# A change to a kernel

A Trainium2 kernel in raw Bass. Each change is traced through the code before it is run; then its result is given, and at the end why.

## The inputs

From the reference program:

~~~python
kernel_name = 'mk_xattn_seq_d2_seqx_r8_d2d27d'
~~~

The reference program's inputs, by name, type and shape:

~~~text
x: float32 [4, 256, 256]
ctx_2048: float32 [4, 512, 256]
mask_BxS2_bf1: bool [4, 512]
L0_xattn_ln1_w: float32 [256]
L0_xattn_ln1_b: float32 [256]
L0_xattn_q_w: float32 [256, 256]
L0_xattn_q_b: float32 [256]
L0_xattn_k_w: float32 [256, 256]
L0_xattn_k_b: float32 [256]
L0_xattn_v_w: float32 [256, 256]
L0_xattn_v_b: float32 [256]
L0_xattn_cproj_w: float32 [256, 256]
L0_xattn_cproj_b: float32 [256]
L0_xattn_ln2_w: float32 [256]
L0_xattn_ln2_b: float32 [256]
L0_xattn_fc_w: float32 [256, 1024]
L0_xattn_fc_b: float32 [1024]
L0_xattn_proj_w: float32 [1024, 256]
L0_xattn_proj_b: float32 [256]
L1_xattn_w_q: float32 [256, 256]
L1_xattn_w_k: float32 [256, 256]
L1_xattn_w_v: float32 [256, 256]
L1_xattn_w_o: float32 [256, 256]
L1_xattn_alpha: float32 []
~~~

## The kernel

This version passes the check below. Parts that the changes do not touch are left out, as marked.

~~~python
from contextlib import ExitStack
import concourse.bass as bass
from concourse import mybir
F32 = mybir.dt.float32
F32R = mybir.dt.float32r
BF16 = mybir.dt.bfloat16
U8 = mybir.dt.uint8
ACT = mybir.ActivationFunctionType
ALU = mybir.AluOpType
AX = mybir.AxisListType
P = 128
B, LQ, D = 4, 256, 256
LK = 512
# ... lines 14 to 19 stand in the diff
FC = INNER // P
GH = 4
NG = H // GH
HC = P // HD
SLOTS = 8
VW = HD + 1
TERMS_Q = (0, 0, 1, 0, 1, 2)
TERMS_K = (0, 1, 0, 2, 1, 0)
ROW_MASK = len(TERMS_Q) * HD
ROW_MAX = ROW_MASK + 1
ROWS = ROW_MAX + 3 * GH
MASKED = 2.0 ** 126
# ... lines 32 to 47 stand in the diff
def build(nc, x, ctx, mask, ln1_w, ln1_b, q_w, q_b, k_w, k_b, v_w, v_b, cproj_w, cproj_b, ln2_w, ln2_b,
          fc_w, fc_b, proj_w, proj_b, l1_q, l1_k, l1_v, l1_o, alpha, out):
    with ExitStack() as stack:
        def sb(name, shape, dt=F32):
            return stack.enter_context(nc.sbuf_tensor(name, shape, dt))
        def ps(name, shape):
            return stack.enter_context(nc.psum_tensor(name, shape, F32))
        def sem(name):
            return stack.enter_context(nc.semaphore(name))
# ... lines 57 to 75 left out
        cb = sb("cb", [P, D])
# ... lines 77 to 93 left out
        vals = sb("vals", [P, TK, H, VW])
# ... lines 95 to 101 left out
        h = sb("h", [P, TQ, D])
        ln2 = sb("ln2", [P, TQ, 9])
        z2 = sb("z2", [P, TQ, D])
        pcx = sb("pcx", [P, TK, D])
        pc = pair("pc", [P, TK, D])
# ... lines 107 to 116 stand in the diff
        gT = [t[:, TK + DC:TK + 2 * DC, :] for t in y]
        def raw(s, j, half):
# ... lines 119 to 122 left out
        raw_p = probs[:, 1, 2:4, :, :].rearrange("p c k n -> p (c k) n")
        s1 = ps("s1", [P, 2, 512])
        s2 = ps("s2", [P, 2, 512])
        om = ps("om", [P, 512])
        pre_ps = ps("pre_ps", [P, 512])
        post_ps = ps("post_ps", [P, 2, 512])
        om_rows = om[:, LQ:LQ + LQ // 2].bitcast(BF16)
        vec_in, bc_in = sem("vec_in"), sem("bc_in")
# ... lines 131 to 137 stand in the diff
        dve_const = sem("dve_const")
        vec_ps, vec_done = sem("vec_ps"), sem("vec_done")
        bq_ps, bq_done, prep_ps, prep_done = sem("bq_ps"), sem("bq_done"), sem("prep_ps"), sem("prep_done")
        w_hi, w_lo = sem("w_hi"), sem("w_lo")
        wp_done, prep_step = sem("wp_done"), sem("prep_step")
        ln1_step, z1_done = sem("ln1_step"), sem("z1_done")
        rstd1, rstd2 = sem("rstd1"), sem("rstd2")
        pre_full, pre_free, pre_hi = sem("pre_full"), sem("pre_free"), sem("pre_hi")
        mask_done, row_done = sem("mask_done"), sem("row_done")
        qr_done, qm_done, q_parts = sem("qr_done"), sem("qm_done"), sem("q_parts")
        kh_done, kr_done, km_done, k_parts = (
            sem("kh_done"), sem("kr_done"), sem("km_done"), sem("k_parts"))
        stacked = [sem("stacked0"), sem("stacked1")]
        s1_full, s1_free = sem("s1_full"), sem("s1_free")
        s2_full, s2_free = sem("s2_full"), sem("s2_free")
        max_step, max_split, rows_ps, rows_in = sem("max_step"), sem("max_split"), sem("rows_ps"), sem("rows_in")
        pv_done, o_done = sem("pv_done"), sem("o_done")
        post_full = [sem("post_full0"), sem("post_full1")]
        post_free = [sem("post_free0"), sem("post_free1")]
# ... lines 157 to 163 stand in the diff
                eng.wait_ge(s, n)
        def await_alone(eng, s, n):
            await_(eng, s, n)
            if not isinstance(n, int):
                eng.nop(nofuse=True)
        def post_use(b, n):
            return n % 2, POST_USES // 2 * b + n // 2 + 1
# ... lines 171 to 177 left out
        def run(eng, iteration, prologue, epilogue):
            prologue()
            iteration(0, True, False)
            with eng.Fori(1, B - 1) as b:
# ... lines 182 to 187 stand in the diff
                await_alone(sp, pre_full, PRE_USES * (b - 1) + 1)
                sp.dma_start(xz[:], x[b].rearrange("(p t) d -> p t d", t=TQ)).then_inc(x_in, 16)
                await_alone(sp, row_done, b)
                sp.dma_start(mask_u[:], mask[b:b + 1, :].partition_broadcast(P) if isinstance(b, int)
# ... lines 192 to 201 stand in the diff
                await_alone(sp, q_parts, b + 1)
                for i, part in enumerate(TERMS_Q):
                    sp.dma_start(q_stack[i * HD:(i + 1) * HD, heads, :], qp[:, part, c, :]).then_inc(stacked[c], 16)
                await_alone(sp, row_done, b + 1)
                sp.dma_start(k_stack[ROW_MASK:ROW_MASK + 1, heads, :],
                             mask_row[0:1, :].unsqueeze(1).to_broadcast([1, HC, LK])).then_inc(stacked[c], 16)
                await_alone(sp, k_parts, 2 * b + c + 1)
                for i, part in enumerate(TERMS_K):
                    sp.dma_start(k_stack[i * HD:(i + 1) * HD, heads, :], kp[:, part, c, :]).then_inc(stacked[c], 16)
            def prologue():
                load_pre(0)
                sp.dma_start(raw_q, q_w.rearrange("(c p) n -> p c n", p=P)).then_inc(wq_in, 16)
                row = 0
                for v in (v_b, ln1_w, ln1_b, ln2_w, ln2_b, fc_b):
                    n = v.shape[0] // P
                    sp.dma_start(vec_rows[row:row + n, :], v.rearrange("(r p) -> r p", p=P)).then_inc(vec_in, 16)
                    row += n
                for i, v in enumerate((q_b, k_b)):
                    sp.dma_start(qk_rows[:, i, :], v.rearrange("(o n) -> o n", o=1)).then_inc(vec_in, 16)
                sp.dma_start(raw_k, k_w.rearrange("(c p) n -> p c n", p=P)).then_inc(wk_in, 16)
                sp.dma_start(raw_v, v_w.rearrange("(c p) n -> p c n", p=P)).then_inc(wv_in, 16)
                for r, w in zip(raw_l1, (l1_q, l1_k, l1_v, l1_o)):
                    sp.dma_start(r, w.rearrange("(c p) n -> p c n", p=P)).then_inc(l1_in, 16)
                sp.dma_start(raw_c, cproj_w.rearrange("(c p) n -> p c n", p=P)).then_inc(wc_in, 16)
                sp.dma_start(raw_f, fc_w.rearrange("(c p) n -> p c n", p=P)).then_inc(wf_in, 16)
                sp.dma_start(raw_p, proj_w.rearrange("(c p) n -> p c n", p=P)).then_inc(wp_in, 16)
                sp.dma_start(cb[:], cproj_b.rearrange("(o n) -> o n", o=1).partition_broadcast(P)).then_inc(bc_in, 16)
                sp.dma_start(pb[:], proj_b.rearrange("(o n) -> o n", o=1).partition_broadcast(P)).then_inc(bc_in, 16)
                sp.dma_start(alpha_c[:], alpha.partition_broadcast(P)).then_inc(bc_in, 16)
                sp.wait_ge(consts, 2)
                for g in range(NG):
# ... lines 233 to 254 stand in the diff
            def product(o, w, wi, v, vi, n, start=True, stop=True):
                for k in range(n):
# ... lines 257 to 260 left out
            def pre(b, n):
                await_(pe, pre_free, PRE_USES * b + n)
                if n == U_ZT:
                    pe.wait_ge(z1_done, b + 1)
                    for c in range(DC):
                        for t in range(TQ):
                            mm = pe.transpose(pre_ps[:, c * LQ + t * P:c * LQ + (t + 1) * P], xz[:, t, chunk(c)], ident[:])
                elif n < U_Q:
                    c = n - U_CT
                    pe.wait_ge(cx_in, 16 * (b + 1))
                    for k in range(TK):
                        mm = pe.transpose(pre_ps[:, chunk(k)], cx[:, k, chunk(c)], ident[:])
                elif n == U_Q:
                    for c in range(DC):
                        mm = product(pre_ps[:, c * LQ:(c + 1) * LQ], wq, lambda w, k: w[:, k, chunk(c)],
                                     zT, lambda v, k: v[:, k, :], DC)
                elif n < U_V:
                    c = n - U_K
                    mm = product(pre_ps[:], wk, lambda w, k: w[:, k, chunk(c)],
                                 cT, lambda v, k: v[:, k, :], DC)
                else:
                    for i in range(2):
                        t = 2 * (n - U_V) + i
                        mm = product(pre_ps[:, i * D:(i + 1) * D], cT, lambda v, k: v[:, k, chunk(t)],
                                     wv, lambda w, k: w[:, k, :], DC)
                mm.then_inc(pre_full, 1)
            def max_tile(b, g, s):
                hd, t = g * GH + s // 2, s % 2
                if s == 0:
                    pe.wait_ge(stacked[g // 2], 16 * STACK_DMAS * (b + 1))
                n = NS * b + SLOTS * g + s
                await_(pe, s1_free, n - 1)
                pe.matmul(s1[:, s % 2, :], q_stack[0:ROW_MAX, hd, chunk(t)], k_stack[0:ROW_MAX, hd, :],
                          start=True, stop=True).then_inc(s1_full, 1)
            def max_rows(b, g):
                pe.wait_ge(max_split, NG * b + g + 1)
                await_(pe, o_done, NG * b + g - 1)
                for t in range(TQ):
                    mm = pe.transpose(om_rows[0:ROWS, chunk(t)], max_cols[:, t, :], ident_b[:])
                mm.then_inc(rows_ps, 1)
            def exp_tile(b, g, s):
                hd = g * GH + s // 2
                if s == 0:
                    pe.wait_ge(rows_in, NG * b + g + 1)
                n = NS * b + SLOTS * g + s
                await_(pe, s2_free, n - 1)
                for i in range(2):
                    k = 2 * (s % 2) + i
                    mm = pe.matmul(s2[:, s % 2, i * LQ:(i + 1) * LQ], k_stack[:, hd, chunk(k)], q_stack[:, hd, :],
                                   start=True, stop=True)
                mm.then_inc(s2_full, 1)
            def pv(b, g, k):
                if k == 0:
                    await_(pe, s2_free, NS * b + SLOTS * (g + 1))
                    pe.wait_ge(pre_free, PRE_USES * (b + 1))
                for j in range(GH):
                    mm = pe.matmul(om[32 * j:32 * j + VW, 0:LQ], vals[:, k, g * GH + j, :], probs[:, g % 2, j, k, :],
                                   start=k == 0, stop=k == TK - 1)
                if k == TK - 1:
                    mm.then_inc(pv_done, 1)
# ... lines 321 to 331 stand in the diff
                    c = int(step[2])
                    pe.wait_ge(pcx_in, 16 * (b + 1))
                    o = open_(W_CT + c)
                    for k in range(TK):
                        mm = pe.transpose(o[:, chunk(k)], pcx[:, k, chunk(c)], ident[:])
                    fill(mm, W_CT + c)
                elif step == "OT":
                    pe.wait_ge(o_done, NG * (b + 1))
# ... lines 340 to 418 left out
            def prologue():
# ... lines 420 to 469 left out
                pe.wait_ge(w_lo, 6)
# ... lines 471 to 494 stand in the diff
                for step in POST_AT.values():
                    post(B - 1, step)
            run(pe, iteration, prologue, epilogue)
        @block.scalar
        def _(act):
            def pre(b, n):
# ... lines 501 to 504 left out
                elif n == U_Q:
                    await_(act, stacked[0], 16 * STACK_DMAS * b)
                    await_(act, stacked[1], 16 * STACK_DMAS * b)
                    await_(act, q_parts, b)
# ... lines 509 to 527 left out
            def rows(b, g):
                act.wait_ge(rows_ps, NG * b + g + 1)
                act.activation(q_stack[ROW_MASK:ROWS, g * GH:(g + 1) * GH, :],
                               om_rows[ROW_MASK:ROWS, :].unsqueeze(1).to_broadcast([ROWS - ROW_MASK, GH, LQ]),
                               ACT.Copy).then_inc(rows_in, 1)
            def exp(b, g, s):
                if s == 0:
                    await_(act, pv_done, NG * b + g - 1)
                act.wait_ge(s2_full, NS * b + SLOTS * g + s + 1)
                k = 2 * (s % 2)
                act.activation(probs[:, g % 2, s // 2, k:k + 2, :],
                               s2[:, s % 2, :].rearrange("p (k n) -> p k n", k=2), ACT.Exp).then_inc(s2_free, 1)
            def o_out(b, g):
                act.wait_ge(pv_done, NG * b + g + 1)
                act.activation(oT[:, g, :], om[:, 0:LQ], ACT.Copy).then_inc(o_done, 1)
            def post(b, step):
                def full(n):
                    bank, count = post_use(b, n)
                    act.wait_ge(post_full[bank], count)
# ... lines 547 to 549 left out
                if step in ("CT0", "CT1"):
                    c = int(step[2])
                    act.activation(pT[0][:, c, :], full(W_CT + c), ACT.Copy).then_inc(post_hi, 1)
                elif step in ("NT", "ZT", "HT"):
                    high(aT[0][:], {"NT": W_NT, "ZT": W_ZT, "HT": W_HT}[step])
                elif step[0] == "F":
                    i = int(step[1])
                    ps_ = full(W_F + i)
# ... lines 558 to 564 stand in the diff
                    high(gT[0], W_G)
                elif step in ("S0", "S1"):
                    t = int(step[1])
                    ps_ = full(W_S + t)
                    act.wait_ge(max1, 2 * b + t + 1)
                    act.wait_ge(cx_split, 2 * b + 2)
                    act.activation(prob1[:, t, :], ps_, ACT.Exp, bias=stat1[:, 0, t:t + 1],
                                   accum_out=stat1[:, 1, t:t + 1]).then_inc(post_free[(W_S + t) % 2], 1)
                elif step in ("PT0", "PT1"):
                    i = int(step[2])
# ... lines 575 to 580 stand in the diff
                act.wait_ge(wq_in, 16)
                for k in range(DC):
                    a = act.activation(parts_of(wq[0][:, k, :]), by_head(raw_q[:, k, :]), ACT.Copy, scale=lnq[:, k:k + 1])
# ... lines 584 to 597 left out
                act.activation(wa[0][:].rearrange("p c n -> p (c n)"), s2[:, 0, :], ACT.Copy, scale=L1_SCALE).then_inc(w_hi, 1)
# ... lines 599 to 601 left out
                act.activation(wo[0][:].rearrange("p c n -> p (c n)"), s1[:, 0, :], ACT.Copy).then_inc(w_hi, 1)
                act.wait_ge(wf_in, 16)
                for k in range(DC):
# ... lines 605 to 630 stand in the diff
            def layer_norm(src, st, z, step, rstd, b, done):
                for t in range(TQ):
                    i = dve.bn_stats(st[:, t, 0:6], src[:, t, :])
                i.then_inc(step, 1)
                await_alone(dve, step, 3 * b + 1)
# ... lines 636 to 639 left out
                dve.tensor_scalar(st[:, :, 8], st[:, :, 7], EPS, None, ALU.add).then_inc(step, 1)
# ... lines 641 to 647 left out
            def take_mask(b):
                dve.wait_ge(mask_in, 16 * (b + 1))
                dve.tensor_copy(mask_f[:].rearrange("q (k p) -> q k p", k=TK),
                                mask_u[:].rearrange("q (p k) -> q k p", k=TK)).then_inc(mask_done, 1)
            def pre(b, n):
                if n < U_Q:
                    i = PRE_SPLITS.index(n)
                    dve.wait_ge(pre_hi, len(PRE_SPLITS) * b + i + 1)
                    j = 0 if n == U_ZT else n - U_CT
                    dst, hi = [t[:].rearrange("p c n -> p (c n)") if n == U_ZT else t[:, j, :]
                               for t in ((zT[1], zT[0]) if n == U_ZT else (cT[1], cT[0]))]
                    dve.tensor_tensor(dst, pre_ps[:], hi.bitcast(F32), ALU.subtract).then_inc(pre_free, 1)
                elif n == U_Q:
                    dve.wait_ge(pre_free, PRE_USES * b + U_Q + 1)
                    dve.tensor_tensor(qf[:], qf[:], qp[:, 0, :, :], ALU.subtract).then_inc(qr_done, 1)
                elif n < U_V:
                    c = n - U_K
                    dve.wait_ge(pre_full, PRE_USES * b + n + 1)
                    dve.wait_ge(mask_done, b + 1)
                    await_(dve, k_parts, 2 * b + c)
                    dve.scalar_tensor_tensor(kf[:], pre_ps[:], bk[:, c:c + 1], mask_f[:], ALU.add, ALU.mult)\
                       .then_inc(pre_free, 1)
                    dve.wait_ge(pre_free, PRE_USES * b + n + 1)
                    dve.wait_ge(kh_done, 2 * b + c + 1)
                    dve.tensor_tensor(kf[:], kf[:], kp[:, 0, c, :], ALU.subtract).then_inc(kr_done, 1)
            def take_max(b, g, s):
                dve.wait_ge(s1_full, NS * b + SLOTS * g + s + 1)
                dve.tensor_reduce(neg_max[:, g % 2, s % 2, s // 2:s // 2 + 1], s1[:, s % 2, :], AX.X, ALU.max,
                                  negate=True).then_inc(s1_free, 1)
            def split_max(b, g):
                step = 3 * (NG * b + g)
                part = [max_cols[:, :, ROW_MAX + i:ROWS:3] for i in range(3)]
                neg = neg_max[:, g % 2, :, :]
                dve.wait_ge(s1_free, NS * b + SLOTS * (g + 1))
                await_(dve, rows_ps, NG * b + g)
                dve.tensor_copy(part[0], neg).then_inc(max_step, 1)
                dve.wait_ge(max_step, step + 1)
                dve.tensor_tensor(max_rest[:], neg, part[0], ALU.subtract).then_inc(max_step, 1)
                dve.wait_ge(max_step, step + 2)
                dve.tensor_copy(part[1], max_rest[:]).then_inc(max_step, 1)
                dve.wait_ge(max_step, step + 3)
                dve.tensor_tensor(part[2], max_rest[:], part[1], ALU.subtract).then_inc(max_split, 1)
            def post(b, step):
                def full(n):
                    bank, count = post_use(b, n)
                    dve.wait_ge(post_full[bank], count)
                    return post_ps[:, bank, :]
                def low(dst, hi, n):
                    dve.wait_ge(post_hi, len(POST_SPLITS) * b + POST_SPLITS.index(n) + 1)
                    dve.tensor_tensor(dst, post_ps[:, n % 2, :].rearrange("p (c n) -> p c n", c=dst.shape[1]),
                                      hi.bitcast(F32), ALU.subtract).then_inc(post_free[n % 2], 1)
# ... lines 699 to 701 left out
                elif step == "OT":
                    for t in range(TQ):
                        o = full(W_OT + t).rearrange("p (h e) -> p h e", h=H)
                        dve.reciprocal(rden[:, t, :], o[:, :, HD]).then_inc(rden_done, 1)
                        dve.wait_ge(rden_done, 2 * b + t + 1)
                        dve.tensor_tensor(z2[:, t, :].rearrange("p (h d) -> p h d", h=H), o[:, :, 0:HD],
                                          rden[:, t, :].unsqueeze(2).to_broadcast([P, H, HD]), ALU.mult)\
                           .then_inc(post_free[(W_OT + t) % 2], 1)
                elif step in ("NT", "ZT", "HT"):
                    low(aT[1][:], aT[0][:], {"NT": W_NT, "ZT": W_ZT, "HT": W_HT}[step])
                elif step == "CP":
                    o = full(W_CP)
                    dve.wait_ge(xb_done, b + 1)
# ... lines 715 to 721 stand in the diff
                    dve.wait_ge(hb_done, b + 1)
                    dve.tensor_tensor(h[:].rearrange("p t n -> p (t n)"), o, h[:].rearrange("p t n -> p (t n)"), ALU.add)\
                       .then_inc(post_free[W_PJ % 2], 1)
                elif step == "G":
                    low(gT[1], gT[0], W_G)
                elif step in ("S0", "S1"):
                    t = int(step[1])
                    dve.tensor_reduce(stat1[:, 0, t:t + 1], full(W_S + t), AX.X, ALU.max, negate=True).then_inc(max1, 1)
                elif step in ("PT0", "PT1"):
                    i = int(step[2])
                    low(p1T[1][:, 2 * i:2 * i + 2, :], p1T[0][:, 2 * i:2 * i + 2, :], W_PT + i)
                elif step == "PC":
                    low(mixT[1], mixT[0], W_PC)
# ... lines 735 to 741 stand in the diff
                    dve.wait_ge(d_step, 2 * b + 2)
                    o = full(W_DL)
                    for t in range(TQ):
# ... lines 745 to 750 stand in the diff
            def prologue():
# ... lines 752 to 759 stand in the diff
                dve.tensor_copy(vecs[:], s2[:, 0, 0:VECS]).then_inc(vec_done, 1)
                dve.wait_ge(vec_done, 1)
                dve.tensor_scalar(lnq[:], vecs[:, V_LN1W:V_LN1W + DC], Q_SCALE, None, ALU.mult).then_inc(vec_done, 1)
                pre(0, U_ZT)
# ... lines 764 to 783 left out
                dve.tensor_scalar(bq[:], s2[:, 1, D:D + DC], Q_SCALE, None, ALU.mult).then_inc(bq_done, 1)
                dve.tensor_copy(bk[:], s2[:, 1, D + DC:D + 2 * DC]).then_inc(bq_done, 1)
# ... lines 786 to 790 left out
                dve.scalar_tensor_tensor(wa[1][:].rearrange("p c n -> p (c n)"), s2[:, 0, :], L1_SCALE,
                                         wa[0][:].rearrange("p c n -> p (c n)").bitcast(F32), ALU.mult, ALU.subtract)\
                   .then_inc(w_lo, 1)
                dve.wait_ge(prep_ps, 2)
# ... lines 795 to 801 stand in the diff
                            wo[0][:].rearrange("p c n -> p (c n)"), 6)
                dve.wait_ge(w_hi, 7)
                for k in range(DC):
                    i = dve.scalar_tensor_tensor(wf[1][:, k, :], raw_f[:, k, :], vecs[:, V_LN2W + k:V_LN2W + k + 1],
                                                 wf[0][:, k, :].bitcast(F32), ALU.mult, ALU.subtract)
                i.then_inc(w_lo, 1)
# ... lines 808 to 835 stand in the diff
            def rstd(st, step, b, done):
                pool.wait_ge(step, 3 * b + 3)
                pool.tensor_tensor(st[:, :, 8], st[:, :, 8], minus_half[:], ALU.pow).then_inc(done, 1)
            def mask_row_of(b):
                await_alone(pool, mask_done, b + 1)
                for c in range(2):
                    await_alone(pool, stacked[c], 16 * STACK_DMAS * b)
                pool.tensor_scalar(mask_row[:], mask_f[0:1, :], -1.0, MASKED, ALU.add, ALU.mult).then_inc(row_done, 1)
            def pre(b, n):
                if n == U_Q:
                    mask_row_of(b)
                    pool.wait_ge(qm_done, b + 1)
                    pool.tensor_tensor(qp[:, 2, :, :], qf[:], qp[:, 1, :, :], ALU.subtract).then_inc(q_parts, 1)
                elif U_K <= n < U_V:
                    c = n - U_K
# ... lines 851 to 863 stand in the diff
                elif step == "CP":
                    rstd(ln2, ln2_step, b, rstd2)
                    pool.wait_ge(z2_done, b + 1)
                    pool.tensor_tensor(h[:], h[:], pb[:].unsqueeze(1).to_broadcast([P, TQ, D]), ALU.add).then_inc(hb_done, 1)
# ... lines 868 to 878 stand in the diff
                pool.wait_ge(pool_step, 2)
                pool.affine_select(out=ident[:], in_=ident[:], compare_op=ALU.not_equal, fill=1.0, base=0,
                                   pattern=[[-1, P]], channel_multiplier=1).then_inc(pool_step, 1)
                pool.affine_select(out=sel_small[:], in_=sel_small[:], compare_op=ALU.is_ge, fill=0.0, base=0,
                                   pattern=[[-3, GH]], channel_multiplier=1).then_inc(pool_step, 1)
                pool.memset(minus_half[:], -0.5).then_inc(pool_step, 1)
                pool.wait_ge(pool_step, 5)
                pool.affine_select(out=sel_small[:], in_=sel_small[:], compare_op=ALU.is_ge, fill=0.0, base=2,
                                   pattern=[[3, GH]], channel_multiplier=-1).then_inc(pool_step, 1)
                pool.tensor_scalar(ident_b[:], ident[:], 1.0, None, ALU.mult).then_inc(consts, 1)
# ... lines 889 to 893 left out
                pool.tensor_scalar(h[:, :, 0:P], vecs[:, V_VB:V_VB + DC].unsqueeze(2).to_broadcast([P, DC, P]), 1.0, None, ALU.mult)\
                    .then_inc(prep_step, 1)
# ... lines 896 to 915 stand in the diff
        "L0_xattn_ln2_w", "L0_xattn_ln2_b", "L0_xattn_fc_w", "L0_xattn_fc_b", "L0_xattn_proj_w",
# ... lines 917 to 936 left out
~~~

## The check

Each version is built for the chip and then run in the instruction-level simulator with its race detector on. The run must end, and the outputs must be finite and agree with the reference within bounds. A version can fail by a data race, a semaphore race, a deadlock, NaN or inf, wrong values, a read of memory that it has not written, or a refusal by the build. The simulator fills memory that was never written with NaN and refuses most reads of bytes that still belong to an earlier tile.

## Change 1, to the kernel above

~~~diff
--- before.py
+++ after.py
@@ -14,6 +14,8 @@
 H, HD = 16, 16
 INNER = 4 * D
 EPS = 1e-5
+GELU_SCALE = (2.0 / 3.141592653589793) ** 0.5
+GELU_CUBIC = 0.044715
 DC = D // P
 TQ = LQ // P
 TK = LK // P
@@ -32,16 +34,21 @@
 Q_SCALE = HD ** -0.5
 L1_SCALE = D ** -0.5
 NS = NG * SLOTS
-V_AT = {6: 0, 7: 1}
-LN1_AT = 4
-PRE_AT = {8: 0, 10: 1, 11: 2, 12: 3, 13: 4, 23: 5}
-POST_AT = {1: "CT0", 5: "CT1", 7: "OT", 9: "NT", 11: "CP", 14: "ZT", 15: "F0", 16: "F1", 17: "F2",
-           18: "F3", 19: "PJ0", 20: "PJ1", 21: "PJ2", 22: "PJ3", 24: "HT", 25: "G", 26: "S0",
-           27: "S1", 28: "PT0", 29: "PT1", 30: "PC", 31: "DL"}
+START = 7
+V_AT = {36: 0, 38: 1}
+LN1_AT = 7
+PRE_AT = {8: 0, 10: 1, 12: 2, 14: 3, 16: 4, 24: 5}
+POST_AT = {7: "OT", 9: "NT", 11: "CP", 12: "CT0", 14: "CT1", 15: "ZT", 16: "F0", 17: "F1", 18: "F2", 19: "F3",
+           23: "PJ0", 24: "PJ1", 25: "PJ2", 26: "PJ3", 28: "HT", 30: "G", 32: "S0", 33: "S1", 34: "PT0",
+           35: "PT1", 36: "PC", 37: "DL"}
+GELU_CUBE, GELU_TANH, GELU_Y = 1, 2, 3
+LOAD_AT, STORE_AT = 8, 38
+MAX_TILES = ((0, 1), (2, 3), (4,), (5,), (6,), (7,), (), ())
+SPLIT_AT, ROWS_AT, O_AT = 5, 7, 5
 U_ZT, U_CT, U_Q, U_K, U_V, PRE_USES = 0, 1, 3, 4, 6, 8
-(W_CT, W_OT, W_NT, W_CP, W_ZT, W_F, W_PJ, W_HT, W_G, W_S, W_PT, W_PC, W_DL,
- POST_USES) = 0, 2, 4, 5, 6, 7, 11, 12, 13, 14, 16, 18, 19, 20
-POST_SPLITS = [W_CT, W_CT + 1, W_NT, W_ZT, W_HT, W_G, W_PT, W_PT + 1, W_PC]
+(W_OT, W_NT, W_CP, W_CT, W_ZT, W_F, W_PJ, W_HT, W_G, W_S, W_PT, W_PC, W_DL,
+ POST_USES) = 0, 2, 3, 4, 6, 7, 11, 12, 13, 14, 16, 18, 19, 20
+POST_SPLITS = [W_NT, W_CT, W_CT + 1, W_ZT, W_HT, W_G, W_PT, W_PT + 1, W_PC]
 PRE_SPLITS = [U_ZT, U_CT, U_CT + 1]
 V_VB, V_LN1W, V_LN1B, V_LN2W, V_LN2B, V_FCB, VECS = 0, 2, 4, 6, 8, 10, 18
 STACK_DMAS = 2 * len(TERMS_Q) + 1
@@ -107,10 +114,11 @@
         pT = pair("pT", [P, DC, LK])
         aT = pair("aT", [P, DC, LQ])
         rden = sb("rden", [P, TQ, H])
-        yf = sb("yf", [P, 2, 2, LQ])
+        fx = sb("fx", [P, 2, 2 * LQ])
         y = pair("y", [P, FC, LQ])
         stat1 = sb("stat1", [P, 4, TQ])
-        sel = yf[0:3 * GH].rearrange("p a b n -> p (a b n)").bitcast(BF16).rearrange("p (h n) -> p h n", h=GH)
+        sel = fx[0:3 * GH].rearrange("p a n -> p (a n)").bitcast(BF16).rearrange("p (h n) -> p h n", h=GH)
+        ft = pcx[:].rearrange("p (t k) d -> p t (k d)", t=2)
         prob1 = pcx[:].rearrange("p (t k) d -> p t (k d)", t=TQ)
         p1T = [t[:, 0:TK, :] for t in y]
         mixT = [t[:, TK:TK + DC, :] for t in y]
@@ -131,7 +139,7 @@
         wq_in, wk_in, wv_in, wc_in = sem("wq_in"), sem("wk_in"), sem("wv_in"), sem("wc_in")
         l1_in, wf_in, wp_in = sem("l1_in"), sem("wf_in"), sem("wp_in")
         x_in, mask_in, cx_in = sem("x_in"), sem("mask_in"), sem("cx_in")
-        h_in, pcx_in, stored = sem("h_in"), sem("pcx_in"), sem("stored")
+        h_in, pcx_in, h_free = sem("h_in"), sem("pcx_in"), sem("h_free")
         sel_in = sem("sel_in")
         pool_step = sem("pool_step")
         consts = sem("consts")
@@ -157,7 +165,8 @@
         post_hi = sem("post_hi")
         cx_split, xb_done, rden_done = sem("cx_split"), sem("xb_done"), sem("rden_done")
         h1_done, ln2_step, z2_done, hb_done = sem("h1_done"), sem("ln2_step"), sem("z2_done"), sem("hb_done")
-        y_hi, y_split = sem("y_hi"), sem("y_split")
+        square, cube_step, cube, tanh_done = sem("square"), sem("cube_step"), sem("cube"), sem("tanh_done")
+        y_done, y_hi, y_split = sem("y_done"), sem("y_hi"), sem("y_split")
         max1, d_step = sem("max1"), sem("d_step")
         def await_(eng, s, n):
             if not isinstance(n, int) or n > 0:
@@ -182,6 +191,14 @@
                 iteration(b, False, False)
             iteration(B - 1, False, True)
             epilogue()
+        def slots(b, last):
+            for at in range(START, START + NS):
+                ab = b + 1 if at >= NS else b
+                yield at, ab, at % NS // SLOTS, at % SLOTS, not (last and at >= NS)
+        def ahead(b, g):
+            return (b, g + 1) if g + 1 < NG else (b + 1, 0)
+        def behind(b, g):
+            return (b, g - 1) if g > 0 else (b - 1, NG - 1)
         @block.sync
         def _(sp):
             def load_pre(b):
@@ -192,10 +209,6 @@
                              else mask[bass.ds(b, 1), :].partition_broadcast(P)).then_inc(mask_in, 16)
                 await_alone(sp, pre_full, PRE_USES * (b - 1) + 3)
                 sp.dma_start(cx[:], ctx[b].rearrange("(p k) d -> p k d", k=TK)).then_inc(cx_in, 16)
-            def load_post(b):
-                await_alone(sp, stored, 16 * b)
-                sp.dma_start(h[:], x[b].rearrange("(p t) d -> p t d", t=TQ)).then_inc(h_in, 16)
-                sp.dma_start(pcx[:], ctx[b].rearrange("(p k) d -> p k d", k=TK)).then_inc(pcx_in, 16)
             def stack_heads(b, c):
                 heads = slice(c * HC, (c + 1) * HC)
                 await_alone(sp, s2_full, NS * (b - 1) + SLOTS * (2 * c + 2))
@@ -233,22 +246,13 @@
                     sp.dma_start(k_stack[ROW_MAX:ROWS, g * GH:(g + 1) * GH, :], sel[:]).then_inc(sel_in, 16)
                 stack_heads(0, 0)
             def iteration(b, first, last):
-                stack_heads(b, 1)
-                if not first:
-                    load_post(b - 1)
                 if not last:
                     load_pre(b + 1)
+                stack_heads(b, 1)
+                if not last:
                     stack_heads(b + 1, 0)
-                if not first:
-                    store(b - 1)
-            def store(b):
-                bank, count = post_use(b, W_DL)
-                await_alone(sp, post_free[bank], count)
-                sp.dma_start(out[b].rearrange("(p t) d -> p t d", t=TQ), h[:]).then_inc(stored, 16)
             def epilogue():
-                load_post(B - 1)
-                store(B - 1)
-                sp.wait_ge(stored, 16 * B)
+                sp.wait_ge(h_free, 16 * (B + 1))
             run(sp, iteration, prologue, epilogue)
         @block.tensor
         def _(pe):
@@ -321,11 +325,11 @@
             def post(b, step):
                 def open_(n):
                     bank, count = post_use(b, n)
-                    await_(pe, post_free[bank], count - 1)
+                    await_(pe, post_free[bank], count)
                     return post_ps[:, bank, :]
                 def ready(n):
                     bank, count = post_use(b, n)
-                    pe.wait_ge(post_free[bank], count)
+                    pe.wait_ge(post_free[bank], count + 1)
                 def fill(mm, n):
                     mm.then_inc(post_full[n % 2], 1)
                 if step in ("CT0", "CT1"):
@@ -471,24 +475,37 @@
                 pe.wait_ge(sel_in, 16 * NG)
                 for s in range(SLOTS):
                     max_tile(0, 0, s)
+                pre(0, U_V)
+                pre(0, U_V + 1)
+                max_rows(0, 0)
+                for s in range(START):
+                    attend(0, 0, s, 0)
+                    attend(0, 0, s, 1)
+            def attend(b, g, s, part):
+                if part == 0:
+                    nb, ng = ahead(b, g)
+                    if not (isinstance(nb, int) and nb == B):
+                        for i in MAX_TILES[s]:
+                            max_tile(nb, ng, i)
+                        if s == ROWS_AT:
+                            max_rows(nb, ng)
+                else:
+                    pb_, pg = behind(b, g)
+                    if s < TK and not (isinstance(pb_, int) and pb_ < 0):
+                        pv(pb_, pg, s)
+                    exp_tile(b, g, s)
             def iteration(b, first, last):
-                for g in range(NG):
-                    for s in range(SLOTS):
-                        at = g * SLOTS + s
-                        if s < 7 and not (last and g == NG - 1):
-                            for i in ((0, 1) if s == 0 else (s + 1,)):
-                                max_tile(b if g + 1 < NG else b + 1, (g + 1) % NG, i)
-                        if not last and at in PRE_AT:
-                            pre(b + 1, PRE_AT[at])
-                        if at in V_AT:
-                            pre(b, U_V + V_AT[at])
-                        if not first and at in POST_AT:
-                            post(b - 1, POST_AT[at])
-                        if s == 0:
-                            max_rows(b, g)
-                        if 2 <= s < 6 and not (first and g == 0):
-                            pv(b if g else b - 1, (g - 1) % NG, s - 2)
-                        exp_tile(b, g, s)
+                for at, ab, g, s, attends in slots(b, last):
+                    if attends:
+                        attend(ab, g, s, 0)
+                    if not last and at in PRE_AT:
+                        pre(b + 1, PRE_AT[at])
+                    if not last and at in V_AT:
+                        pre(b + 1, U_V + V_AT[at])
+                    if not first and at in POST_AT:
+                        post(b - 1, POST_AT[at])
+                    if attends:
+                        attend(ab, g, s, 1)
             def epilogue():
                 for k in range(TK):
                     pv(B - 1, NG - 1, k)
@@ -558,7 +575,7 @@
                     if i >= 2:
                         act.wait_ge(y_split, 4 * b + i - 1)
                     for j in range(2):
-                        a = act.activation(yf[:, i % 2, j, :], ps_[:, j * LQ:(j + 1) * LQ], ACT.Gelu_apprx_tanh,
+                        a = act.activation(fx[:, i % 2, j * LQ:(j + 1) * LQ], ps_[:, j * LQ:(j + 1) * LQ], ACT.Identity,
                                            bias=bf[:, 2 * i + j:2 * i + j + 1])
                     a.then_inc(post_free[(W_F + i) % 2], 1)
                 elif step == "G":
@@ -575,6 +592,17 @@
                     high(p1T[0][:, 2 * i:2 * i + 2, :], W_PT + i)
                 elif step == "PC":
                     high(mixT[0], W_PC)
+            def gelu_tanh(b, i):
+                act.wait_ge(cube, 4 * b + i + 1)
+                act.activation(ft[:, i % 2, :], ft[:, i % 2, :], ACT.Tanh, scale=GELU_SCALE).then_inc(tanh_done, 1)
+            def load_post(b):
+                act.wait_ge(h_free, 16 * (b + 1))
+                act.dma_start(h[:], x[b].rearrange("(p t) d -> p t d", t=TQ)).then_inc(h_in, 16)
+                act.dma_start(pcx[:], ctx[b].rearrange("(p k) d -> p k d", k=TK)).then_inc(pcx_in, 16)
+            def store(b):
+                bank, count = post_use(b, W_DL)
+                act.wait_ge(post_free[bank], count + 1)
+                act.dma_start(out[b].rearrange("(p t) d -> p t d", t=TQ), h[:]).then_inc(h_free, 16)
             def prologue():
                 act.wait_ge(vec_done, 2)
                 pre(0, U_ZT)
@@ -605,26 +633,46 @@
                     a = act.activation(wf[0][:, k, :], raw_f[:, k, :], ACT.Copy, scale=vecs[:, V_LN2W + k:V_LN2W + k + 1])
                 a.then_inc(w_hi, 1)
                 act.wait_ge(w_lo, 7)
-                act.wait_ge(wp_done, 2)
+                act.wait_ge(wp_done, 3)
+                pre(0, U_V)
+                pre(0, U_V + 1)
+                rows(0, 0)
+                for s in range(START):
+                    attend(0, 0, s)
+            def attend(b, g, s):
+                nb, ng = ahead(b, g)
+                if s == ROWS_AT and not (isinstance(nb, int) and nb == B):
+                    rows(nb, ng)
+                pb_, pg = behind(b, g)
+                if s == O_AT and not (isinstance(pb_, int) and pb_ < 0):
+                    o_out(pb_, pg)
+                exp(b, g, s)
             def iteration(b, first, last):
-                for g in range(NG):
-                    for s in range(SLOTS):
-                        at = g * SLOTS + s
-                        if s == 0:
-                            rows(b, g)
-                        exp(b, g, s)
-                        if s == 6 and not (first and g == 0):
-                            o_out(b if g else b - 1, (g - 1) % NG)
-                        if not last and at in PRE_AT:
-                            pre(b + 1, PRE_AT[at])
-                        if at in V_AT:
-                            pre(b, U_V + V_AT[at])
-                        if not first and at in POST_AT:
+                for at, ab, g, s, attends in slots(b, last):
+                    if not first and at == LOAD_AT:
+                        load_post(b - 1)
+                    if not last and at in PRE_AT:
+                        pre(b + 1, PRE_AT[at])
+                    if not last and at in V_AT:
+                        pre(b + 1, U_V + V_AT[at])
+                    if not first:
+                        if at in POST_AT:
                             post(b - 1, POST_AT[at])
+                        if POST_AT.get(at - GELU_TANH, "")[:1] == "F":
+                            gelu_tanh(b - 1, int(POST_AT[at - GELU_TANH][1]))
+                    if attends:
+                        attend(ab, g, s)
+                    if not first and at == STORE_AT:
+                        store(b - 1)
             def epilogue():
+                load_post(B - 1)
                 o_out(B - 1, NG - 1)
-                for step in POST_AT.values():
-                    post(B - 1, step)
+                for at in range(START, START + NS):
+                    if at in POST_AT:
+                        post(B - 1, POST_AT[at])
+                    if POST_AT.get(at - GELU_TANH, "")[:1] == "F":
+                        gelu_tanh(B - 1, int(POST_AT[at - GELU_TANH][1]))
+                store(B - 1)
             run(act, iteration, prologue, epilogue)
         @block.vector
         def _(dve):
@@ -715,7 +763,7 @@
                     dve.tensor_tensor(h[:].rearrange("p t n -> p (t n)"), o, h[:].rearrange("p t n -> p (t n)"), ALU.add)\
                        .then_inc(post_free[W_CP % 2], 1)
                     bank, count = post_use(b, W_CP)
-                    dve.wait_ge(post_free[bank], count)
+                    dve.wait_ge(post_free[bank], count + 1)
                     layer_norm(h, ln2, z2, ln2_step, rstd2, b, z2_done)
                 elif step == "PJ3":
                     o = full(W_PJ)
@@ -735,7 +783,7 @@
                 elif step == "DL":
                     for n in range(2):
                         bank, count = post_use(b, W_S + n)
-                        dve.wait_ge(post_free[bank], count)
+                        dve.wait_ge(post_free[bank], count + 1)
                     dve.reciprocal(stat1[:, 2, :], stat1[:, 1, :]).then_inc(d_step, 1)
                     dve.wait_ge(d_step, 2 * b + 1)
                     dve.tensor_scalar(stat1[:, 3, :], stat1[:, 2, :], alpha_c[:, 0:1], None, ALU.mult).then_inc(d_step, 1)
@@ -745,6 +793,16 @@
                         i = dve.scalar_tensor_tensor(h[:, t, :], o[:, t * D:(t + 1) * D], stat1[:, 3, t:t + 1], h[:, t, :],
                                                      ALU.mult, ALU.add)
                     i.then_inc(post_free[W_DL % 2], 1)
+            def gelu_cube(b, i):
+                f = ft[:, i % 2, :]
+                dve.wait_ge(square, 4 * b + i + 1)
+                dve.tensor_scalar(f, f, GELU_CUBIC, 1.0, ALU.mult, ALU.add).then_inc(cube_step, 1)
+                dve.wait_ge(cube_step, 4 * b + i + 1)
+                dve.tensor_tensor(f, f, fx[:, i % 2, :], ALU.mult).then_inc(cube, 1)
+            def gelu_y(b, i):
+                dve.wait_ge(tanh_done, 4 * b + i + 1)
+                dve.scalar_tensor_tensor(fx[:, i % 2, :], ft[:, i % 2, :], 1.0, fx[:, i % 2, :], ALU.add, ALU.mult)\
+                   .then_inc(y_done, 1)
             def low_weights(dst, src, hi, n):
                 dve.wait_ge(w_hi, n)
                 return dve.tensor_tensor(dst, src, hi.bitcast(F32), ALU.subtract).then_inc(w_lo, 1)
@@ -752,8 +810,8 @@
                 dve.memset(max_cols[:], 0.0).then_inc(dve_const, 1)
                 dve.wait_ge(dve_const, 1)
                 dve.memset(max_cols[:, :, ROW_MASK:ROW_MAX], 1.0).then_inc(dve_const, 1)
-                dve.memset(om[:], 0.0).then_inc(dve_const, 1)
-                dve.memset(vals[:, :, :, HD:VW], 1.0).then_inc(dve_const, 1)
+                dve.memset(om[:], 0.0).then_inc(post_free[0], 1)
+                dve.memset(vals[:, :, :, HD:VW], 1.0).then_inc(post_free[1], 1)
                 norm_x(0)
                 dve.memset(q_stack[ROW_MASK:ROWS, :, :], 1.0).then_inc(dve_const, 1)
                 dve.wait_ge(vec_ps, 1)
@@ -795,7 +853,7 @@
                 dve.tensor_copy(z2[:].rearrange("p c n -> p (c n)"), s2[:, 1, :]).then_inc(prep_done, 1)
                 dve.wait_ge(bc_in, 48)
                 dve.wait_ge(prep_ps, 3)
-                dve.tensor_tensor(cb[:], s1[:, 1, 0:D], cb[:], ALU.add)
+                dve.tensor_tensor(cb[:], s1[:, 1, 0:D], cb[:], ALU.add).then_inc(h_free, 16)
                 dve.tensor_tensor(bf[:], s1[:, 1, D:D + FC], vecs[:, V_FCB:VECS], ALU.add).then_inc(prep_done, 1)
                 low_weights(wc[1][:], raw_c, wc[0][:], 5)
                 low_weights(wo[1][:].rearrange("p c n -> p (c n)"), s1[:, 0, :],
@@ -808,28 +866,38 @@
                 for s in range(SLOTS):
                     take_max(0, 0, s)
                 split_max(0, 0)
+                for s in range(START):
+                    attend(0, 0, s)
+            def attend(b, g, s):
+                nb, ng = ahead(b, g)
+                if not (isinstance(nb, int) and nb == B):
+                    for i in MAX_TILES[s]:
+                        take_max(nb, ng, i)
+                    if s == SPLIT_AT:
+                        split_max(nb, ng)
+            def post_slot(b, at):
+                if at in POST_AT:
+                    post(b, POST_AT[at])
+                if POST_AT.get(at - GELU_CUBE, "")[:1] == "F":
+                    gelu_cube(b, int(POST_AT[at - GELU_CUBE][1]))
+                if POST_AT.get(at - GELU_Y, "")[:1] == "F":
+                    gelu_y(b, int(POST_AT[at - GELU_Y][1]))
             def iteration(b, first, last):
-                for g in range(NG):
-                    for s in range(SLOTS):
-                        at = g * SLOTS + s
-                        ahead = not (last and g == NG - 1)
-                        nb, ng = (b if g + 1 < NG else b + 1), (g + 1) % NG
-                        if s < 7 and ahead:
-                            for i in ((0, 1) if s == 0 else (s + 1,)):
-                                take_max(nb, ng, i)
-                        if s == 6 and ahead:
-                            split_max(nb, ng)
-                        if not last and at == LN1_AT:
+                for at, ab, g, s, attends in slots(b, last):
+                    if attends:
+                        attend(ab, g, s)
+                    if not last:
+                        if at == LN1_AT:
                             norm_x(b + 1)
-                        if not last and at in PRE_AT:
+                        if at in PRE_AT:
                             if PRE_AT[at] == U_Q:
                                 take_mask(b + 1)
                             pre(b + 1, PRE_AT[at])
-                        if not first and at in POST_AT:
-                            post(b - 1, POST_AT[at])
+                    if not first:
+                        post_slot(b - 1, at)
             def epilogue():
-                for step in POST_AT.values():
-                    post(B - 1, step)
+                for at in range(START, START + NS):
+                    post_slot(B - 1, at)
             run(dve, iteration, prologue, epilogue)
         @block.gpsimd
         def _(pool):
@@ -851,13 +919,10 @@
                     pool.wait_ge(km_done, 2 * b + c + 1)
                     pool.tensor_tensor(kp[:, 2, c, :], kf[:], kp[:, 1, c, :], ALU.subtract).then_inc(k_parts, 1)
             def post(b, step):
-                if step == "CT0":
+                if step == "OT":
                     pool.wait_ge(h_in, 16 * (b + 1))
                     pool.tensor_tensor(h[:], h[:], cb[:].unsqueeze(1).to_broadcast([P, TQ, D]), ALU.add).then_inc(xb_done, 1)
-                elif step == "CT1":
-                    pool.wait_ge(pcx_in, 16 * (b + 1))
-                    bank, count = post_use(b - 1, W_PC)
-                    await_alone(pool, post_full[bank], count)
+                    await_alone(pool, pcx_in, 16 * (b + 1))
                     pool.tensor_scalar(pc[0][:], pcx[:], 1.0, None, ALU.mult).then_inc(cx_split, 1)
                     pool.wait_ge(cx_split, 2 * b + 1)
                     pool.tensor_tensor(pc[1][:], pcx[:], pc[0][:].bitcast(F32), ALU.subtract).then_inc(cx_split, 1)
@@ -868,11 +933,19 @@
                 elif step[0] == "F":
                     i = int(step[1])
                     bank, count = post_use(b, W_F + i)
-                    await_alone(pool, post_free[bank], count)
-                    pool.tensor_scalar(y[0][:, 2 * i:2 * i + 2, :], yf[:, i % 2, :, :], 1.0, None, ALU.mult).then_inc(y_hi, 1)
-                    pool.wait_ge(y_hi, 4 * b + i + 1)
-                    pool.tensor_tensor(y[1][:, 2 * i:2 * i + 2, :], yf[:, i % 2, :, :],
-                                       y[0][:, 2 * i:2 * i + 2, :].bitcast(F32), ALU.subtract).then_inc(y_split, 1)
+                    pool.wait_ge(post_free[bank], count + 1)
+                    pool.tensor_tensor(ft[:, i % 2, :], fx[:, i % 2, :], fx[:, i % 2, :], ALU.mult).then_inc(square, 1)
+            def gelu_split(b, i):
+                await_alone(pool, y_done, 4 * b + i + 1)
+                hi, lo = [t[:, 2 * i:2 * i + 2, :].rearrange("p c n -> p (c n)") for t in y]
+                pool.tensor_scalar(hi, fx[:, i % 2, :], 1.0, None, ALU.mult).then_inc(y_hi, 1)
+                pool.wait_ge(y_hi, 4 * b + i + 1)
+                pool.tensor_tensor(lo, fx[:, i % 2, :], hi.bitcast(F32), ALU.subtract).then_inc(y_split, 1)
+            def post_slot(b, at):
+                if POST_AT.get(at - GELU_Y, "")[:1] == "F":
+                    gelu_split(b, int(POST_AT[at - GELU_Y][1]))
+                if at in POST_AT:
+                    post(b, POST_AT[at])
             def prologue():
                 pool.memset(ident[:], 0.0).then_inc(pool_step, 1)
                 pool.memset(sel_small[:], 1.0).then_inc(pool_step, 1)
@@ -896,20 +969,22 @@
                 for n in (U_Q, U_K, U_K + 1):
                     pre(0, n)
                 pool.wait_ge(wp_in, 16)
+                pool.tensor_scalar(raw_p, raw_p, 0.5, None, ALU.mult).then_inc(wp_done, 1)
+                pool.wait_ge(wp_done, 1)
                 pool.tensor_scalar(wp[0][:], raw_p, 1.0, None, ALU.mult).then_inc(wp_done, 1)
-                pool.wait_ge(wp_done, 1)
+                pool.wait_ge(wp_done, 2)
                 pool.tensor_tensor(wp[1][:], raw_p, wp[0][:].bitcast(F32), ALU.subtract).then_inc(wp_done, 1)
             def iteration(b, first, last):
-                for at in range(NS):
+                for at in range(START, START + NS):
                     if not last and at == LN1_AT:
                         rstd(ln1, ln1_step, b + 1, rstd1)
                     if not last and at in PRE_AT:
                         pre(b + 1, PRE_AT[at])
-                    if not first and at in POST_AT:
-                        post(b - 1, POST_AT[at])
+                    if not first:
+                        post_slot(b - 1, at)
             def epilogue():
-                for step in POST_AT.values():
-                    post(B - 1, step)
+                for at in range(START, START + NS):
+                    post_slot(B - 1, at)
             run(pool, iteration, prologue, epilogue)
 _INS = ["x", "ctx_2048", "mask_BxS2_bf1", "L0_xattn_ln1_w", "L0_xattn_ln1_b", "L0_xattn_q_w", "L0_xattn_q_b",
         "L0_xattn_k_w", "L0_xattn_k_b", "L0_xattn_v_w", "L0_xattn_v_b", "L0_xattn_cproj_w", "L0_xattn_cproj_b",
~~~

### Trace

Step 1. The diff, in order.
- Constants: adds GELU_SCALE and GELU_CUBIC. Re-lays V_AT, PRE_AT and POST_AT on slots 7..38, adds GELU_CUBE, GELU_TANH, GELU_Y = 1, 2, 3, and renumbers W_* and POST_SPLITS.
- Buffers: `yf` becomes `fx` [P, 2, 512]; `sel` is carved from `fx`; `ft` is a new view of `pcx`, the same bytes as `prob1`.
- Semaphores: `stored` goes; `h_free`, `square`, `cube_step`, `cube`, `tanh_done`, `y_done` arrive.
- Helpers `slots`, `ahead`, `behind`.
- sync: loses load_post and store; load_pre now precedes stack_heads(b, 1); the epilogue waits on `h_free`.
- tensor: post_free counts go up by one; prologue gains V, max_rows and attend for slots 0..6; iteration is re-slotted.
- scalar: F writes `fx` with Identity; gelu_tanh, load_post, store are added; `wp_done` 3; re-slotted.
- vector: counts plus one, gelu_cube, gelu_y, memset increments moved to post_free, `cb` add increments `h_free` by 16, re-slotted.
- gpsimd: context split moves into "OT"; F becomes a square; gelu_split is added; `raw_p` is halved.

Step 2. Do the renumbered banks match issue order? W_OT 0,1, NT 2, CP 3, CT 4,5, ZT 6, F 7..10, PJ 11, HT 12, G 13, S 14,15, PT 16,17, PC 18, DL 19. POST_AT runs OT, NT, CP, CT0, CT1, ZT, F0..F3, PJ, HT, G, S0, S1, PT0, PT1, PC, DL. They agree, ten uses per bank. The two memsets give each post_free one starting increment. The printed waits add one: `await_(pe, post_free[bank], count)` to open, `count + 1` for done. POST_SPLITS is in the same order.

Step 3. dve_const drops from five printed increments to three. The only printed wait is `dve.wait_ge(dve_const, 1)`. Lines 340 to 418 and 420 to 469 are left out, so a larger hidden wait cannot be excluded or asserted.

Step 4. h and pcx reload. `act.wait_ge(h_free, 16 * (b + 1))`: for b=0 this is 16, met by the DVE `cb` add. For b=1 it is 32, met by store(0). Store(0) waits for the W_DL release, behind PE's PC and DL, so pcx, pc and h are no longer read. The removed pool wait on W_PC is covered through `h_in`. The final sync wait is 16*(B+1) = 80: 16 plus four stores. The counts balance. The Trainium skill's overview gives compute semaphores an increment of 1; it does not say that a DVE increment of 16 is refused, so this remains a small doubt about the build.

Step 5. `ft` over pcx. The square for F0 writes ft after `pool.wait_ge(post_free[bank], count + 1)`, which is ACT's Identity for F0. That follows PE's fill for F0, which follows CT0 and CT1 in PE order, and matmuls complete in program order as the Trainium skill's TensorE page states. The PE reads of pcx are therefore over. `prob1` is written at S0, after PJ and HT, so gelu_y's reads of ft are over too, through y_split.

Step 6. V re-slotting. In iteration b, V for batch b+1 is at slots 36 and 38. pv(b, 3) is at slots 32..35. PE order puts the last read of `vals` before the V fill, and ACT writes vals after that fill. The first pv of batch b+1 waits for `pre_free` at PRE_USES*(b+2), its own batch being b+1. Closed for the printed lines.

Step 7. The sync order. load_pre(b+1) waits on pre_full 8b+1, row_done b+1 and 8b+3, all given by work for batch b that finished earlier. stack_heads(b, 1) waits on s2_full 32b and k_parts 2b+2, both issued by the end of iteration b-1 or in the prologue. PE first needs `stacked[1]` at slot 8. No cycle here.

Step 8. The arithmetic of the new GELU: fx²·0.044715+1, times fx, tanh with sqrt(2/pi), then (tanh+1)·fx. The missing half is in `raw_p` times 0.5, before wp[0] and wp[1] are formed, ordered by wp_done 1 and 2. Values would be right.

Step 9. The chain through the four F steps, batch 0, in iteration b=1. `fx` has two slots, i % 2.
Slot 16: ACT post F0 writes fx[0]. Pool squares it.
Slot 17: ACT post F1 writes fx[1]. `at - GELU_TANH` is 15, "ZT", so no tanh. DVE does gelu_cube(0, 0) and increments `cube` to 1.
Slot 18: ACT's code is `if at in POST_AT: post(b - 1, POST_AT[at])` first, then `if POST_AT.get(at - GELU_TANH, "")[:1] == "F": gelu_tanh(...)`. POST_AT[18] is "F2".

Step 10. Can ACT's F2 proceed? With i=2 and b=0 the kept line `if i >= 2: act.wait_ge(y_split, 4 * b + i - 1)` asks for y_split ≥ 1. Who increments y_split? Only the last line of pool's gelu_split. Call (0, 0) is at pool slot 19 and starts with `await_alone(pool, y_done, 1)`. y_done comes only from DVE's gelu_y(0, 0), at DVE slot 19, which starts with `dve.wait_ge(tanh_done, 1)`. tanh_done comes only from ACT's gelu_tanh(0, 0), which ACT issues at slot 18 after post F2.
So ACT waits at F2 for a value that its own later instruction must start.

Step 11. Could anything break this ring? y_split starts at zero, and batch 0 is the first to use it, so no earlier increment can satisfy 1. The two-slot reuse gives F2 a real dependence on the split of F0. ACT is strict FIFO in the Trainium skill's PSUM page, and a wait in its stream stops what follows. In the old kernel y_split depended only on pool work after ACT's own F0, so the same wait was satisfiable. The new chain passes back through ACT with tanh two slots behind, while F2 is also two slots behind F0 and is issued first.

Step 12. The other engines confirm the stop. Pool at slot 18 squares F2: it waits for ACT's release of W_F+2, which never comes, so gelu_split at slot 19 is not even reached. DVE reaches gelu_y(0, 0) at slot 19 at the latest and stops on tanh_done. PE stops at the PJ steps or in attend when ACT no longer releases s2.

Step 13. The remaining place: `wp_done` 3 is met by pool's three increments, so the ACT prologue passes; the sel alias of fx is read out before PE's `sel_in` wait, long before F0.

Step 14. Weighing. The ring ACT F2 → y_split → y_done → tanh_done → ACT is certain on every schedule, at slot 18 of iteration 1. The doubts on dve_const and the 16-step DVE increment rest on unseen lines or unstated rules, and rank below it. Forecast: the run stalls with ACT waiting for y_split ≥ 1.

Verdict before the run: it deadlocks (chance of passing: 3 in 100).

### Result

The version deadlocked.

~~~text
DeadlockException: Deadlock detected!
simulate(): machine quiescent with 16 timeline(s) still parked — deadlock:
  Core 0: PL waits for ACT, ACT waits for PL.
  The program has branches, so an instruction said to be still to come may never run.
  Core 0: PL is stuck at I-3899 (TensorTensor, kernel.py:937): post_free1 (Sem160) is 5 and must be
~~~

## Trying a fix

Step 10 found the ring; step 12 names PL's stop. `post_free1` at 5 is F0's release; F2 needs 6, though the message is cut there. Pool also squares F2 (slot 18) before its own `gelu_split(0, 0)` (19), so reordering ACT alone fails: F2 must come three slots after F0.

~~~diff
--- before.py
+++ after.py
@@ -39,5 +39,5 @@
 LN1_AT = 7
 PRE_AT = {8: 0, 10: 1, 12: 2, 14: 3, 16: 4, 24: 5}
-POST_AT = {7: "OT", 9: "NT", 11: "CP", 12: "CT0", 14: "CT1", 15: "ZT", 16: "F0", 17: "F1", 18: "F2", 19: "F3",
+POST_AT = {7: "OT", 9: "NT", 11: "CP", 12: "CT0", 14: "CT1", 15: "ZT", 16: "F0", 17: "F1", 19: "F2", 20: "F3",
            23: "PJ0", 24: "PJ1", 25: "PJ2", 26: "PJ3", 28: "HT", 30: "G", 32: "S0", 33: "S1", 34: "PT0",
            35: "PT1", 36: "PC", 37: "DL"}
~~~

ACT issues tanh for F0 at slot 18, before F2 at 19; Pool splits F0 before squaring F2 at 19. F1 and F3 repeat this at 20. Bank order and counts stay. F3's split moves to 23, the slot of PJ0, but needs nothing from PJ0. The left-out PJ waits and the later post steps, not yet reached in the failed run, are the remaining risk, a modest one. Chance of passing: 87 in 100.

The patched version passed the check.

The run confirms the respacing: F0's tanh and split now precede F2 on ACT and Pool. The patched version was not run on a chip. "F2 must come three slots after F0" is too strict: with these offsets it needs at least three, and changed offsets could serve too. The patch cures the ring. It leaves slot 18 without a post step and brings F3's split from one slot before PJ0 into PJ0's slot 23.

## Why change 1 failed

The deciding rule comes from the code: each engine meets its waits in program order, so no engine may issue a step that waits for an `fx` slot, directly or through another engine, ahead of its own step that the freeing of that slot needs. In the old kernel Pool split F0 straight after ACT's F0, with no return through ACT. ACT's strict FIFO order, cited in step 11, closes the ring through ACT on a chip too (not run).

The trace in hindsight. The forecast was right, and steps 9 to 11 decided it; step 12 also has the pair that stopped. One sentence of step 12 is false: at slot 19 DVE's `post_slot` issues `gelu_cube(0, 2)` before `gelu_y(0, 0)`, so DVE stops there on `square` ≥ 3, which Pool's blocked F2 square must supply, and never reaches the wait on `tanh_done`. The forecast does not rest on it. Step 3 left the dve_const count to unseen lines, and step 4 doubted the DVE increment of 16 on `h_free`. The patched version keeps both and passed, so both doubts are settled for the build and the simulator.

To carry over. When a stage chain is lengthened in a slot schedule, compare its slot distance with the distance at which its double buffer is reused, on every engine in the chain. On each engine, a step that the freeing of a slot needs must be issued before any step that waits for that slot, directly or through another engine.
